# A change to a kernel

A Trainium2 kernel in raw Bass. Each change is traced through the code before it is run; then its result is given, and at the end why.

## The inputs

The reference program's inputs, by name, type and shape:

~~~text
x: float32 [8, 100, 512]
ctx_2048: float32 [8, 361, 512]
L0_attn_proj_in_w: float32 [512, 512]
L0_attn_proj_in_b: float32 [512]
L0_attn_proj_out_w: float32 [512, 512]
L0_attn_proj_out_b: float32 [512]
L0_attn_A: float32 [512, 16]
L0_attn_B_w: float32 [16, 512]
L0_attn_C_w: float32 [512, 16]
L0_attn_D_param: float32 [512]
L0_xattn_ln_w: float32 [512]
L0_xattn_ln_b: float32 [512]
L0_xattn_wq: float32 [2048, 512]
L0_xattn_wq_scale: float32 []
L0_xattn_q_in_scale: float32 [512]
L0_xattn_wqx: float32 [2048, 512]
L0_xattn_wqx_scale: float32 []
L0_xattn_qx_in_scale: float32 [512]
L0_xattn_wk: float32 [1024, 512]
L0_xattn_wk_scale: float32 []
L0_xattn_k_in_scale: float32 [512]
L0_xattn_wv: float32 [1024, 512]
L0_xattn_wv_scale: float32 []
L0_xattn_v_in_scale: float32 [512]
L0_xattn_w_kv_x: float32 [2048, 512]
L0_xattn_qln_w: float32 [128]
L0_xattn_qln_b: float32 [128]
L0_xattn_kln_w: float32 [128]
L0_xattn_kln_b: float32 [128]
L0_xattn_qxln_w: float32 [128]
L0_xattn_qxln_b: float32 [128]
L0_xattn_kxln_w: float32 [128]
L0_xattn_kxln_b: float32 [128]
L0_xattn_wproj: float32 [512, 4096]
L0_xattn_proj_w_scale: float32 []
L0_xattn_proj_in_scale: float32 []
L0_xattn_proj_smooth: float32 [4096]
L0_ffn_w1: float32 [2048, 512]
L0_ffn_b1: float32 [2048]
L0_ffn_w2: float32 [512, 2048]
L0_ffn_b2: float32 [512]
L1_attn_wq: float32 [512, 3072]
L1_attn_wkv_a: float32 [512, 192]
L1_attn_wkv_b: float32 [128, 4096]
L1_attn_wo: float32 [2048, 512]
L1_xattn_q_w: float32 [512, 512]
L1_xattn_q_b: float32 [512]
L1_xattn_k_w: float32 [512, 512]
L1_xattn_k_b: float32 [512]
L1_xattn_v_w: float32 [512, 512]
L1_xattn_v_b: float32 [512]
L1_xattn_k_img_w: float32 [512, 512]
L1_xattn_k_img_b: float32 [512]
L1_xattn_v_img_w: float32 [512, 512]
L1_xattn_v_img_b: float32 [512]
L1_xattn_o_w: float32 [512, 512]
L1_xattn_o_b: float32 [512]
L1_xattn_norm_q_w: float32 [512]
L1_xattn_norm_k_w: float32 [512]
L1_xattn_norm_k_img_w: float32 [512]
L1_ffn_w_gate_up: float32 [4096, 512]
L1_ffn_w_proj: float32 [512, 2048]
~~~

## The kernel

This version passes the check below. Parts that the changes do not touch are left out, as marked.

~~~python
import numpy as np
import concourse.bass as bass
from concourse import mybir
from contextlib import ExitStack
F32 = mybir.dt.float32
BF16 = mybir.dt.bfloat16
F32R = mybir.dt.float32r
I16 = mybir.dt.int16
ACT = mybir.ActivationFunctionType
ALU = mybir.AluOpType
AX_X = mybir.AxisListType.X
P = 128
B, T, D = 8, 100, 512
N = B * T
C = D // P
HALF = N // 2
TC = 361
S = 16
# ... lines 19 to 27 left out
PARAM_AT, _at = {}, 0
for _name, _w in PARAM_WIDTHS.items():
    PARAM_AT[_name] = _at
# ... lines 31 to 42 left out
def layer_norm(nc, core, tag, src, dst, eps, affine=None, fetch=None):
    QUARTER = N // 4
    with ExitStack() as ctx:
        cen = ctx.enter_context(nc.sbuf_tensor(f"{tag}_cen", [P, C, N], F32))
        sq = ctx.enter_context(nc.sbuf_tensor(f"{tag}_sq", [P, C, N], F32))
        std = ctx.enter_context(nc.sbuf_tensor(f"{tag}_std", [P, N], F32))
        spare = ctx.enter_context(nc.sbuf_tensor(f"{tag}_spare", [P, 1], F32))
        mean_ready, cen_ready, sq_ready, var_ready, std_ready, inv_ready, scaled = (core.sem(f"{tag}_{n}") for n in (
# ... lines 51 to 73 left out
        def _(act):
# ... lines 75 to 81 left out
            if affine:
                for i, tok in enumerate(quarters):
                    act.wait_ge(scaled, i + 1)
                    for c in range(C):
                        act.activation(dst[:, c, tok], cen[:, c, tok], ACT.Identity,
                                       scale=core.param(affine[0], c), bias=core.param(affine[1], c))
# ... lines 88 to 98 left out
class HalfNorm:
    def __init__(self, core, tag, src, dst, eps, mean_bank, var_banks, sem=None, row_sums=()):
        self.row_sums = row_sums
        self.core, self.src, self.dst, self.eps = core, src, dst, eps
# ... lines 103 to 170 left out
    def scale(self, dve, u, i):
# ... lines 172 to 179 left out
def mixer_stage(nc, core, a, fetch):
    X = core.X
    with ExitStack() as ctx:
        def sb(name, shape, dt=F32):
            return ctx.enter_context(nc.sbuf_tensor(f"mix_{name}", shape, dt))
# ... lines 185 to 218 left out
        def tokens(halves):
# ... lines 220 to 223 left out
        def _(sp):
# ... lines 225 to 231 left out
            sp.dma_start(core.ident[:, :], a["ident"]).then_inc(sem["ident_in"], 16)
            fetch(sp)
            sp.wait_ge(sem["zeros"], 1)
            for h in range(2):
                sp.wait_ge(sem["acc_ready"], adds_through(max(n for n, (halves, l) in enumerate(lag_groups) if h in halves)))
                for j in range(LAGS):
                    rows = slice(j * S, (j + 1) * S)
# ... lines 239 to 298 left out
            act.dma_start(core.params[:, :], a["params"]).then_inc(sem["params_in"], 16)
# ... lines 300 to 374 left out
        def _(pool):
            pool.memset(moved[:, :], 0.0).then_inc(sem["zeros"], 1)
            for n, (halves, l) in enumerate(lag_groups):
# ... lines 378 to 384 left out
                pool.tensor_tensor(out, out, lagged(prod[:, n % 4, :], halves, m),
                                   ALU.add).then_inc(sem["acc_ready"], 1)
            for n, (h, c) in enumerate(groups[:-1]):
                pool.wait_ge(sem["out_res"], n + 1)
                pool.tensor_tensor(X[:, c, cols(h)], X[:, c, cols(h)], res[:, c, :],
                                   ALU.add).then_inc(sem["out_ready"], 1)
# ... lines 391 to 396 left out
GW = sum(KIND_COLS)
ROUND = 1.5 * 2.0 ** 20
PARTS = 5
# ... lines 400 to 403 left out
CTX_SLOTS = 2
EXPONENT_BITS = 0x7F80
FP8_MIN_NORMAL = 2.0 ** -6
# ... lines 407 to 413 stand in the diff
    units = [(h, n) for h in range(2) for n in range(4)]
    scale_inputs_after = {0: 1, 6: 2, 8: 3, 11: 4, 13: 5, 15: 6, 18: 7}
    scale_weights_after = {1: 1, 2: 2, 4: 3, 5: 4, 7: 5}
    with ExitStack() as ctx:
        def sb(name, shape, dt=F32):
            return ctx.enter_context(nc.sbuf_tensor(f"nq_{name}", shape, dt))
# ... lines 420 to 422 left out
        third = sb("context", [P, C, TC])
# ... lines 424 to 427 left out
        gain, shift, spare = sb("gain", [P, 4, C]), sb("shift", [P, 4, C]), sb("spare", [P, 1])
        stage = sb("stage", [P, STAGES, D])
        last_stage = core.norm_std[0:B, 0:D]
        S_ = {n: core.sem(f"nq_{n}") for n in (
            "x_added", "mean_ready", "cen_ready", "sq_ready", "sq_added", "var_ready", "all_ready", "one_ready", "inv_ready", "lno_ready",
            "one_inv", "ratio", "in_recip", "gains", "scaled", "clip_done", "exponent", "magic", "summed", "quantised",
            "w_sum", "w_mean", "w_scaled", "w_hi", "w_lo", "v_rest", "v_mid", "v_low", "edge", "v_mm", "v_out")}
        v_saved = [core.sem(f"nq_v_saved{r}") for r in range(STAGES)]
        block = ctx.enter_context(nc.Block())
        def half_of(h):
            return slice(h * HALF, (h + 1) * HALF)
        def quarter_of(q):
            return slice(q * QUARTER, (q + 1) * QUARTER)
        def spread(t):
            return t.unsqueeze(1).broadcast_to([P, C, QUARTER])
        def rows_of(u):
            return TILES[V_UNITS[u][1]][1] if u < len(V_UNITS) else B
        @block.sync
        def _(sp):
# ... lines 447 to 453 stand in the diff
                        sp.dma_start(slots[b % 3], a["context"][b + 3]).then_inc(ring_in[b % 3], 16)
                    else:
# ... lines 456 to 462 stand in the diff
        def _(pe):
            def average(bank, h, added, done):
                pe.wait_ge(added, 2 * h + 2)
                pe.matmul(psum[:, bank, 0:HALF], core.avg[:, :], work[:, 0, half_of(h)], start=True, stop=True).then_inc(done, 1)
            def value_unit(u):
                b, i = V_UNITS[u]
                t0, rows = TILES[i]
                if i == 0:
                    pe.wait_ge(ring_in[b % 3], 16 * (b // 3 + 1))
# ... lines 472 to 479 left out
            pe.wait_ge(early_in["values"], 32)
# ... lines 481 to 493 left out
        def _(act):
            def scale_weights(j):
                if j == 0:
                    act.wait_ge(S_["w_mean"], 1)
                if j == PARTS:
                    for k in range(C):
                        last = act.activation(w_raw[:, k, V_COL:V_COL + P], w_raw[:, k, V_COL:V_COL + P], ACT.Copy,
                                              scale=core.param("v_in", k))
# ... lines 502 to 512 left out
            def scale_inputs(j):
# ... lines 514 to 519 left out
                for c in range(C):
                    last = act.activation(work[:, c, half_of(j % 2)], cen[:, c, half_of(h)], ACT.Identity,
                                          scale=gain[:, n, c:c + 1], bias=shift[:, n, c:c + 1])
# ... lines 523 to 594 left out
                dve.tensor_tensor(t, y[:, r], m[:, r], ALU.add).then_inc(S_["summed"], 1)
# ... lines 596 to 646 left out
def grouped_attention(nc, core, a, xqf, xqv, w_raw, weights, kv_raw, o_raw, yf, abs_sums, tern, last_rows_saved,
                      first_contexts, std_rows):
    X, psum, ctxT, nrm, two, v3 = core.X, core.psum, core.ctx, tern.nrm, weights.two, weights.v3
    R2 = TILES[2][1]
    with ExitStack() as ctx:
        def sb(name, shape, dt=F32):
            return ctx.enter_context(nc.sbuf_tensor(f"qa_{name}", shape, dt))
# ... lines 654 to 660 left out
        rows = core.norm_std[0:PARTS, 0:HALF]
# ... lines 662 to 668 left out
        out_scale, spare = sb("out_scale", [P, 1]), sb("spare", [P, 1])
        mx, nm, sums, rsum = sb("mx", [T, 4]), sb("nm", [T, 4]), sb("sums", [T, 4]), sb("rsum", [T, 4])
        prob = sb("prob", [T, 2, TC + T])
        pT = sb("pT", [P, 8, T])
# ... lines 673 to 678 left out
        S_ = {n: core.sem(f"qa_{n}") for n in (
            "measured",
            "w_in", "kv_in", "o_in", "sm_in", "scales",
            "w_sum", "w_mean", "w_scaled", "w_hi", "w_lo", "v_scaled", "v_hi", "v_rest", "v_mid", "v_low",
            "o_hi", "o_lo", "rsm_ready", "row_scale_in",
            "unit_mm", "raw_ready", "sq_ready", "hi_ready", "lo_ready", "var_mm", "rows_std", "inv_ready", "inv_saved", "inv_in",
# ... lines 685 to 765 left out
        def _(pe):
            ident = core.ident
# ... lines 768 to 906 left out
        def _(act):
# ... lines 908 to 941 left out
            def exps(n):
                act.wait_ge(S_["nm_ready"], n + 1)
                for h in range(2):
                    act.activation(prob[:, h, 0:TC], psum[0:T, 6 + h, 0:TC], ACT.Exp, scale=QK_SCALE,
                                   bias=nm[:, h:h + 1], accum_out=sums[:, h:h + 1])
                    last = act.activation(prob[:, h, TC:TC + T], psum[0:T, 6 + h, TC:TC + T], ACT.Exp,
                                          scale=QK_SCALE, bias=nm[:, 2 + h:3 + h], accum_out=sums[:, 2 + h:3 + h])
# ... lines 949 to 1095 left out
                dve.tensor_scalar(nm[:, :], mx[:, :], -QK_SCALE, None, ALU.mult).then_inc(S_["nm_ready"], 1)
# ... lines 1097 to 1270 left out
def ternary_ffn_stage(nc, core, a, tern, early):
    X, psum = core.X, core.psum
    LEAD, nrm, half = 2, tern.nrm, core.half
    with ExitStack() as ctx:
        def sb(name, shape, dt=F32):
            return ctx.enter_context(nc.sbuf_tensor(f"tf_{name}", shape, dt))
# ... lines 1277 to 1281 left out
        spare = sb("spare", [P, 1])
        parts = sb("parts", [P, 2, C, N], F32R)
        S_ = {n: core.sem(f"tf_{n}") for n in (
            "part_hi", "part_lo", "last_mean", "up_low", "down_low", "up_ready", "down_ready", "h_mm", "hid_ready", "hi_ready", "h2_ready", "y_all", "y_out")}
# ... lines 1286 to 1468 left out
def gated_ffn_stage(nc, core, a, w, nrm, scratch):
    X, psum = core.X, core.psum
    with ExitStack() as ctx:
        def sb(name, shape, dt=F32):
            return ctx.enter_context(nc.sbuf_tensor(f"gf_{name}", shape, dt))
# ... lines 1474 to 1477 left out
        sq, ssq, rms = sb("sq", [P, 2, HALF]), sb("ssq", [P, 2, HALF]), sb("rms", [P, 2, HALF])
        scaled = sb("scaled", [P, C, HALF])
        spare = sb("spare", [P, 1])
        S_ = {n: core.sem(f"gf_{n}") for n in (
            "zeroed", "part_hi", "part_lo", "h_mm", "gate_ready", "hid_ready", "hi_ready", "h2_ready", "y_all", "y_out",
            "sq_ready", "ssq_ready", "ssq_mm", "rms_ready", "inv_ready", "scaled_ready", "last_mean", "saved")}
# ... lines 1484 to 1703 left out
NOPE, ROPE, LORA, HEADS = 128, 64, 128, 16
QUADS = HEADS // 4
LA_SCALE = float(1.0 / np.sqrt(NOPE + ROPE))
class LatentEarly:
    def __init__(self, nc, ctx):
        self.both = ctx.enter_context(nc.sbuf_tensor("la_w_both", [P, 2 * C * 2 * P], F32))
# ... lines 1710 to 1712 left out
        self.w_qt = ctx.enter_context(nc.sbuf_tensor("la_w_qt", [P, 4, D], F32))
# ... lines 1714 to 1720 left out
class TernaryEarly:
    LEAD, SLOTS = 3, 8
    def __init__(self, nc, core, w_raw):
        self.core = core
        self.first = w_raw[:, :, :].rearrange("p c o -> p (c o)").rearrange("p (s x) -> p s x", s=self.LEAD)
        self.nrm = HalfNorm(core, "tf_ln", core.X, core.X, 1e-5, (5, 7, 6, None), ((7, 7), (6, 6), (7, 7), (5, 6)),
                            nc.alloc_semaphore, [("mean", 2), ("var", 2)])
        (self.totalled, self.all_sum, self.scale_ready, self.half_ready) = self.sems = tuple(
            nc.alloc_semaphore(f"tf_{n}") for n in ("totalled", "all_sum", "scale_ready", "half_ready"))
# ... lines 1730 to 1738 left out
class LastGated:
    def __init__(self, nc, core, ctx):
# ... lines 1741 to 1743 left out
        self.stored = nc.alloc_semaphore("gf_stored_beside")
        self.image_keys_in, self.context_in = (nc.alloc_semaphore(f"itp_{n}") for n in ("image_keys_in", "first_context_in"))
def latent_attention_stage(nc, core, a, Y, nrm, early, last, scratch, stored):
# ... lines 1747 to 1754 left out
    X, psum = core.X, core.psum
# ... lines 1756 to 1768 left out
    with ExitStack() as ctx:
        def sb(name, shape, dt=F32):
            return ctx.enter_context(nc.sbuf_tensor(f"la_{name}", shape, dt))
        w_a, w_rot, w_qt, w_kt = early.w_a, early.w_rot, early.w_qt, early.w_kt
        w_q, w_vt = sb("w_q", [P, C, 4 * LORA]), sb("w_vt", [P, 4, LORA])
# ... lines 1774 to 1778 left out
        qT, q_rot, oT = core.room[:, 1], sb("q_rot", [P, 2, N]), sb("oT", [P, 4, N])
        by_cos, by_sin = sb("by_cos", [P, 2, HALF]), sb("by_sin", [P, 2, HALF])
        mx, nm, sums, rsum = (sb(x, [T, 2, 4]) for x in ("mx", "nm", "sums", "rsum"))
        prob, pT = sb("prob", [T, 2, 4, T]), sb("pT", [T, 2, 4, T])
        spare = sb("spare", [P, 4])
        raw = sb("gf_raw", [P, 2, 3, D])
        mag, sign, scale = (sb(f"gf_{x}", [P, 2, 3, D], BF16) for x in ("mag", "sign", "scale"))
# ... lines 1786 to 1790 left out
        S_ = {n: core.sem(f"la_{n}") for n in (
            "tables_in", "values_in", "join_mm", "join_out", "lat_t", "lat_s_out", "lat_mm", "lat_out", "krot_parts", "krot_ready", "masks",
            "unit_mm", "act", "dve", "turned", "qrot_ready", "s_mm", "max_done", "nm_ready", "exp_done", "rsum_ready",
            "prob_ready", "pt_mm", "pt_out", "o_mm", "o_out", "proj_mm", "proj_out", "copied",
            "gw_ready", "mag_ready", "sign_ready", "sum_mm", "scale_ready", "big_ready", "big_scale", "what_ready",
            "diff_ready", "made_ready")}
        S_.update(wa_in=early.wa_in, wrot_in=early.wrot_in, keys_in=early.keys_in)
# ... lines 1798 to 1840 left out
        def _(pe):
            ident = core.ident
# ... lines 1843 to 2026 left out
        def _(dve):
# ... lines 2028 to 2032 left out
                dve.tensor_scalar(nm[:, r, :], mx[:, r, :], -LA_SCALE, None, ALU.mult).then_inc(S_["nm_ready"], 1)
# ... lines 2034 to 2069 left out
                dve.tensor_tensor(by_batch(by_cos[:, i, :]), by_batch(raw), four(cos), ALU.mult).then_inc(S_["turned"], 1)
# ... lines 2071 to 2088 left out
            for h in range(2):
                for j in range(2):
                    rows = slice(j * ROPE, (j + 1) * ROPE)
# ... lines 2092 to 2143 left out
        def _(pool):
# ... lines 2145 to 2158 left out
            def quad(g):
                for x in range(4 if g + 1 < QUADS else 3):
# ... lines 2161 to 2164 left out
                    pool.dma_start(scratch[g, x], made[x % 2][:, :, :].rearrange("p u o -> p (u o)").bitcast(F32)).then_inc(stored, 16)
                    if x == 1 or (x == 3 and g + 1 < QUADS):
                        pool.wait_ge(stored, g * 64 + 16 * (x + 1))
            for g in range(QUADS):
                quad(g)
IMG = 257
# ... lines 2171 to 2177 stand in the diff
        v = outer.enter_context(nc.sbuf_tensor("it_v", [P, B, 3, D], F32))
# ... lines 2179 to 2185 stand in the diff
        h = 2 * p + j
        rows = slice((h % 4) * HD, (h % 4 + 1) * HD)
        mm = pe.matmul(psum[0:T, 2 * (p % 2) + j, 0:TC], qn[rows, h // 4, b * T:(b + 1) * T],
                       kT[rows, h // 4, b, :], start=True, stop=True)
    return mm
def image_text_projections(nc, core, a, Y, qn, kT, v, rms, values, early, last, scratch, stored):
    X, psum = core.X, core.psum
    EPS = 1e-5
    RING = 3
    groups = [("k", 0, 0, TC), ("k", 1, 0, TC), ("q", 0, 0, HALF), ("k", 2, 0, TC), ("k", 3, 0, TC), ("q", 1, 0, HALF)] + [
        ("k", b, 0, TC) for b in range(4, B)]
    with ExitStack() as ctx:
        def sb(name, shape, dt=F32):
            return ctx.enter_context(nc.sbuf_tensor(f"itp_{name}", shape, dt))
        w = [sb("w_q", [P, C, D]), early.w_qt, sb("w_kt", [P, C, D])]
        ctxT = sb("context", [P, RING, C, TC])
        sq = early.both[:, 0:C * HALF].rearrange("p (c t) -> p c t", c=C)
# ... lines 2203 to 2209 stand in the diff
        block = ctx.enter_context(nc.Block())
        def half_of(h):
            return slice(h * HALF, (h + 1) * HALF)
        def quarter_of(q):
            return slice(q * QUARTER, (q + 1) * QUARTER)
        def spread(t):
            return t.unsqueeze(1).broadcast_to([P, C, QUARTER])
# ... lines 2217 to 2227 left out
        def _(sp):
# ... lines 2229 to 2234 left out
            sp.dma_start(w[0][:, :, :], a["it_q"]).then_inc(S_["w_q"], 16)
            load_context(2)
            for b in range(B):
# ... lines 2238 to 2244 stand in the diff
        @block.tensor
        def _(pe):
            def mean(h):
                pe.wait_ge(S_["ln_summed"], 2 * h + 2)
                pe.matmul(psum[:, 6 + h, 0:HALF], core.avg[:, :], qn[:, 0, half_of(h)], start=True, stop=True).then_inc(
                    S_["mean_ready"], 1)
            def variance(h):
                pe.wait_ge(S_["sq_added"], 2 * h + 2)
                pe.matmul(psum[:, 6 + h, 0:HALF], core.avg[:, :], qn[:, 0, half_of(h)], start=True, stop=True).then_inc(
                    S_["var_ready"], 1)
            def products(g, c, q, segment):
                x0, x1, wi, _, _ = segment
# ... lines 2257 to 2272 left out
            image, text = segments(groups[0])
# ... lines 2274 to 2304 left out
        def _(act):
            def root(n):
# ... lines 2307 to 2309 left out
                act.activation(rms[:, n % 2, 0:width(groups[n])], psum[:, 4 + n % 2, 0:width(groups[n])], ACT.Sqrt,
                               scale=1.0 / D, bias=core.eps[1e-6]).then_inc(S_["rms_ready"], 1)
# ... lines 2312 to 2341 left out
        def _(pool):
            def between_sums(n):
                pool.wait_ge(S_["sq_summed"], 2 * n + 2)
            for y in range(3):
                between_sums(1 + y // 2)
                pool.tensor_tensor(last.diff[:, y, :], last.what[:, y, :], last.gw[:, y, :], ALU.subtract).then_inc(
                    S_["last_diff"], 1)
            for y in range(3):
                between_sums(2 + (1 + y) // 2)
# ... lines 2351 to 2359 stand in the diff
            def add_rows(h, src, done):
                dve.tensor_tensor(qn[:, 0:2, half_of(h)], src[:, 0:2, half_of(h)], src[:, 2:4, half_of(h)], ALU.add).then_inc(
# ... lines 2362 to 2369 stand in the diff
                dve.tensor_tensor(Y[:, :, quarter_of(q)], Y[:, :, quarter_of(q)], spread(mean), ALU.subtract).then_inc(
                    S_["cen_ready"], 1)
            for h in range(2):
                dve.wait_ge(S_["ln_sq_ready"], 2 * h + 2)
                add_rows(h, qn, S_["sq_added"])
            for h in range(2):
                dve.wait_ge(S_["std_ready"], h + 1)
                dve.reciprocal(std[:, half_of(h)], std[:, half_of(h)]).then_inc(S_["ln_inv_ready"], 1)
                dve.wait_ge(S_["ln_inv_ready"], h + 1)
                for q in (2 * h, 2 * h + 1):
                    dve.tensor_tensor(X[:, :, quarter_of(q)], Y[:, :, quarter_of(q)], spread(std[:, quarter_of(q)]),
                                      ALU.mult).then_inc(S_["ln_normed"], 1)
            for n, g in enumerate(groups):
                dve.wait_ge(S_["sq_ready"], n + 1)
                if n + 1 == len(groups):
                    parts = [sq[:, c, 0:width(g)] for c in range(C)]
                    dve.wait_ge(S_["sq_summed"], 2 * n)
                    dve.tensor_tensor(parts[0], parts[0], parts[1], ALU.add).then_inc(S_["sq_summed"], 1)
                    dve.wait_ge(S_["sq_summed"], 2 * n + 1)
                    dve.tensor_tensor(parts[0], parts[0], parts[2], ALU.add).then_inc(S_["sq_summed"], 1)
                    dve.wait_ge(S_["sq_summed"], 2 * n + 2)
                    dve.wait_ge(S_["sq_ready"], n + 2)
                    dve.tensor_tensor(parts[0], parts[0], parts[3], ALU.add).then_inc(S_["sq_summed"], 1)
                    continue
                for i, terms in enumerate((2, 1)):
# ... lines 2395 to 2397 left out
                    dve.tensor_tensor(into, into, other, ALU.add).then_inc(S_["sq_summed"], 1)
                dve.wait_ge(S_["rms_ready"], n + 1)
                r = rms[:, n % 2, 0:width(g)]
                dve.reciprocal(r, r).then_inc(S_["inv_ready"], 1)
                dve.wait_ge(S_["inv_ready"], n + 1)
                for c in range(C):
                    for x0, x1, _, _, nw in segments(g):
# ... lines 2405 to 2411 stand in the diff
    LAST = B * PAIRS - 1
    AT_ROOT = 400
    turns = {3: 0, 4: 1, 5: 2, 6: 3}
# ... lines 2415 to 2449 stand in the diff
                mm = pair_scores(pe, psum, qn, kT, b, p)
                if b and p in turns:
                    pe.wait_ge(S_["wide_ready"], b)
                    mm = turn_roots(p, turns[p])
# ... lines 2454 to 2485 stand in the diff
            def keep_busy(count):
                for i in range(count):
                    pe.matmul(psum[:, 6 + i % 2, 0:HALF], core.ones[:, :], qn[:, i % C, 0:HALF], start=True, stop=True)
            keep_busy(8)
            for n, (b, p) in enumerate(order):
                pe.wait_ge(S_["exp_done"], n + 1)
                if n + 2 <= LAST:
                    scores(*order[n + 2])
                turn_probs(n, p)
                if n:
                    weigh(*order[n - 1])
            def project(i):
                c, h = i % C, i // C
                if 2 <= i < C:
                    pe.wait_ge(S_["proj_out"], i - 1)
                for k in range(C):
                    mm = pe.matmul(project_bank(i), w_o[:, k, c * P:(c + 1) * P], oT[:, k, h * HALF:(h + 1) * HALF],
                                   start=(k == 0), stop=(k == C - 1))
                mm.then_inc(S_["proj_mm"], 1)
            weigh(B - 1, PAIRS - 1)
            pe.wait_ge(S_["wo_in"], 16)
            pe.wait_ge(S_["o_out"], B // 2)
            project(0)
            pe.wait_ge(S_["wide_ready"], B)
            for p, c in turns.items():
                if p >= 5:
                    pe.wait_ge(S_["r_out"], (B - 1) * C + c - 1)
                turn_roots(p, c).then_inc(S_["s_mm"], 1)
            for i in range(1, C):
                project(i)
            pe.wait_ge(S_["o_out"], B)
            project(C)
            pe.wait_ge(S_["proj_out"], C)
            nrm.mean(pe, 0)
# ... lines 2520 to 2523 left out
        @block.scalar
        def _(act):
            def result_out(b):
# ... lines 2527 to 2535 stand in the diff
                if n >= 2:
                    act.wait_ge(S_["pt_mm"], n - 1)
# ... lines 2538 to 2544 stand in the diff
                    result_out(b - 1)
            result_out(B - 1)
            act.activation(spare[:, :], core.eps[1.0], ACT.Sqrt)
            for i in range(2):
                nrm.square(act, 0, i)
            for i in range(2):
                nrm.root(act, 0, i)
            act.activation(spare[:, :], core.eps[1.0], ACT.Silu)
        @block.vector
# ... lines 2554 to 2578 stand in the diff
                dve.tensor_copy(pT[0:R2, n % 2, 4:6, :],
                                psum[0:R2, 5, 0:2 * T].rearrange("p (i t) -> p i t", t=T)).then_inc(S_["pt_out"], 1)
            def normalise_last(i):
                if i < 2 * C:
                    c = i // 2
                    x0, x1, nw = ((0, IMG, "nki_w"), (IMG, TC, "nk_w"))[i % 2]
                    keys = kT[:, c, B - 1, x0:x1]
                    dve.wait_ge(S_["last_inv"], 1)
                    last = dve.scalar_tensor_tensor(keys, keys, core.param(nw, c), last_rms[:, x0:x1], ALU.mult, ALU.mult)
                    if i == 2 * C - 1:
                        last.then_inc(S_["last_keys"], 1)
            v_b, v_img_b = (core.params[:, PARAM_AT[x]:PARAM_AT[x] + C] for x in ("v_b", "v_img_b"))
            dve.tensor_tensor(vb[:, :], v_b, v_img_b, ALU.add).then_inc(S_["vb_ready"], 1)
            maxima(0)
# ... lines 2593 to 2598 stand in the diff
                normalise_last(n)
                if p == PAIRS - 1:
                    roots(b)
            for i, (p, c) in enumerate(turns.items()):
                dve.wait_ge(S_["s_mm"], LAST + i)
                roots_out(p, c, B - 1)
            def add_out(i):
                c, h = i % C, i // C
                dve.wait_ge(S_["proj_mm"], i + 1)
                xs = X[:, c, h * HALF:(h + 1) * HALF]
                dve.scalar_tensor_tensor(xs, project_bank(i), core.param("o_b", c), xs, ALU.add,
                                         ALU.add).then_inc(S_["proj_out"], 1)
            for i in range(C):
                add_out(i)
            dve.wait_ge(S_["proj_out"], C)
# ... lines 2614 to 2619 left out
            nrm.scale(dve, 0, 0)
            add_out(C + 2)
            nrm.scale(dve, 0, 1)
# ... lines 2623 to 2641 stand in the diff
        core.psum = ctx.enter_context(nc.psum_tensor("psum", [P, 8, 512], F32))
        core.bank = [core.psum[:, i, :] for i in range(8)]
        def sb(name, shape, dt=F32):
            return ctx.enter_context(nc.sbuf_tensor(name, shape, dt))
        core.X = sb("X", [P, C, N])
        core.room, core.norm_std = sb("room", [P, 2, C, N]), sb("norm_std", [P, N])
        core.room_at = lambda at, width: core.room[:, :, :, :].rearrange("p i c t -> p (i c t)")[:, at:at + width]
        core.keep = sb("keep", [P, 4 * HALF], F32R)
        core.params = sb("params", [P, NPARAM])
        core.ident, core.avg = sb("ident", [P, P]), sb("avg", [P, P])
        core.ones = sb("ones", [P, P])
        core.same64 = sb("same64", [P, P], BF16)
        consts = sb("consts", [P, 6])
        core.eps = {1e-5: consts[:, 0:1], 1e-6: consts[:, 1:2], 1.0: consts[:, 2:3],
                    float(np.finfo(np.float32).eps): consts[:, 3:4], -1.0: consts[:, 4:5], 1e-5 * 1e-5: consts[:, 5:6]}
# ... lines 2657 to 2663 stand in the diff
        middle = ctx.enter_context(ExitStack())
        early = LatentEarly(nc, middle)
        lead = middle.enter_context(ExitStack())
        w_raw = lead.enter_context(nc.sbuf_tensor("qa_w_raw", [P, C, GW], F32))
        tern = TernaryEarly(nc, core, w_raw)
        with ExitStack() as front:
            core.ctx = front.enter_context(nc.sbuf_tensor("context", [P, CTX_SLOTS, C, TC], F32))
            kv_raw = early.both[:, 0:2 * C * 256].rearrange("p (s c o) -> p s c o", s=2, c=C)
            o_raw = early.w_qt
            yf = early.w_kt[:, :, :].rearrange("p h l -> p (h l)")[:, 0:4 * T].rearrange("p (j t) -> p j t", t=T)
            w_vi = early.both[:, 0:2 * C * 256].rearrange("p (c o) -> p c o", c=C)
            early_in = {n: nc.alloc_semaphore(f"early_{n}_in") for n in ("values", "weights")}
            early_in["last_rows_saved"] = nc.alloc_semaphore("nq_last_rows_saved")
            early_in["first_contexts"] = [nc.alloc_semaphore(f"qa_first_context{r}") for r in range(CTX_SLOTS)]
            ring_in = [nc.alloc_semaphore(f"nq_context_in{r}") for r in range(CTX_SLOTS + 1)]
            def fetch_early(sp):
                sp.dma_start(w_vi, a["it_vi"]).then_inc(early_in["values"], 16)
                sp.dma_start(o_raw[:, :, :], a["it_vt"]).then_inc(early_in["values"], 16)
                sp.dma_start(w_raw[:, :, :], a["qa_w"][0]).then_inc(early_in["weights"], 16)
                for b in range(CTX_SLOTS):
                    sp.dma_start(core.ctx[:, b], a["context"][b]).then_inc(ring_in[b], 16)
            mixer_stage(nc, core, a, fetch_early)
            core.release()
            xqf = front.enter_context(nc.sbuf_tensor("qa_xqf", [P, 3, C, N], F32R))
            xqv = core.room_at(2 * PARTS * HALF, C * N // 2).bitcast(BF16).rearrange("p (c t) -> p c t", c=C)
# ... lines 2689 to 2695 stand in the diff
            core.release()
            core.held.append(last_rows_saved)
            core.held += first_contexts
            grouped_attention(nc, core, a, xqf, xqv, w_raw, weights, kv_raw, o_raw, yf, abs_sums, tern, last_rows_saved,
# ... lines 2700 to 2704 left out
        with ExitStack() as rest:
            stored = nc.alloc_semaphore("gf_stored")
            Y = core.room[:, 0]
            last = LastGated(nc, core, rest)
            latent_attention_stage(nc, core, a, Y, tern.nrm, early, last, scratch, stored)
            core.release()
# ... lines 2711 to 2717 stand in the diff
            gated_ffn_stage(nc, core, a, w, nrm, scratch)
            core.release()
# ... lines 2720 to 2722 left out
def columns(v):
    v = np.asarray(v)
    return np.broadcast_to(v.reshape(1, 1), (P, 1)) if v.size == 1 else v.reshape(-1, P).T
# ... lines 2726 to 2753 left out
def lay_out(i):
    i = {k: np.asarray(v) for k, v in i.items()}
    l0, l1 = "L0_xattn_", "L1_xattn_"
    src = dict(proj_in_b="L0_attn_proj_in_b", proj_out_b="L0_attn_proj_out_b", D_param="L0_attn_D_param",
# ... lines 2758 to 2765 left out
               nq_w=l1 + "norm_q_w", nk_w=l1 + "norm_k_w", nki_w=l1 + "norm_k_img_w")
    packed = []
    for name in PARAM_WIDTHS:
        cols = columns(i[src[name]])
# ... lines 2770 to 2776 left out
    return dict(
        x=k_major(x.T), params=np.ascontiguousarray(np.concatenate(packed, axis=1)),
        ident=np.eye(P, dtype=np.float32),
# ... lines 2780 to 2810 left out
~~~

## The check

Each version is built for the chip and then run in the instruction-level simulator with its race detector on. The run must end, and the outputs must be finite and agree with the reference within bounds. A version can fail by a data race, a semaphore race, a deadlock, NaN or inf, wrong values, a read of memory that it has not written, or a refusal by the build. The simulator fills memory that was never written with NaN and refuses most reads of bytes that still belong to an earlier tile. The race detector takes semaphore waits and drains, with what follows from them, as order. Queue order serves between TensorE's matmuls and transposes, except in the row-tile case below; on another engine it does not order a compute instruction's write after an earlier compute instruction's read, whatever the distance. It also counts as data races, when nothing orders them, two engines on one PSUM bank and 32-partition quadrant, reads included; two matmuls from different row tiles of one tiling mode into one bank and quadrant; and two Pool instructions in which different Q7 cores both read or both write the same 16 partitions, the cores being counted from each operand's start partition. A wait on an engine's compute instruction covers its earlier compute instructions. Most reads of SBUF or PSUM bytes last written under another tensor's name are refused, padding included.

## Change 1, to the kernel above

~~~diff
--- before.py
+++ after.py
@@ -407,7 +407,7 @@
 TILES = [(0, P), (P, P), (2 * P, TC - 2 * P)]
 QK_SCALE = float(1.0 / np.sqrt(P))
 V_UNITS = [(b, i) for b in range(B) for i in range(3)]
-def norm_quantise_stage(nc, core, a, tokens, w_raw, weights, w_vi, w_vt, early_in, ring_in, values, last_rows):
+def norm_quantise_stage(nc, core, a, tokens, w_raw, weights, w_vi, w_vt, early_in, ring_in, values):
     X, psum = core.X, core.psum
     EPS = 1e-5
     RING, STAGES = 4, 4
@@ -447,7 +447,8 @@
             sp.dma_start(third[:, :, :], a["context"][2]).then_inc(ring_in[2], 16)
             for u, (b, i) in enumerate(V_UNITS):
                 sp.wait_ge(S_["v_out"], u + 1)
-                sp.dma_start(values[b, i, 0:rows_of(u)], stage[0:rows_of(u), u % STAGES, :]).then_inc(v_saved[u % STAGES], 16)
+                first = int(i == 2)
+                sp.dma_start(values[b, i, first:rows_of(u)], stage[first:rows_of(u), u % STAGES, :]).then_inc(v_saved[u % STAGES], 16)
                 if i == 2 and b + 3 != B:
                     sp.wait_ge(S_["edge"], b + 1)
                     if b + 3 < B:
@@ -456,7 +457,7 @@
                         sp.dma_start(slots[b % 3], a["context"][b % 3]).then_inc(early_in["first_contexts"][b % 3], 16)
             u = len(V_UNITS)
             sp.wait_ge(S_["v_out"], u + 1)
-            sp.dma_start(last_rows, last_stage).then_inc(early_in["last_rows_saved"], 16)
+            sp.dma_start(values[:, 2, 0, :], last_stage).then_inc(early_in["last_rows_saved"], 16)
             for r in range(STAGES):
                 sp.wait_ge(v_saved[r], 16 * len(range(r, u, STAGES)))
         @block.tensor
@@ -2171,7 +2172,7 @@
 TXT = TC - IMG
 HD = 32
 IT_SCALE = float(1.0 / np.sqrt(np.float32(HD)))
-def image_text_stage(nc, core, a, Y, values, last_rows, early, nrm, last, scratch, stored):
+def image_text_stage(nc, core, a, Y, values, early, nrm, last, scratch, stored):
     with ExitStack() as outer:
         qn = core.room[:, 1]
         kT = outer.enter_context(nc.sbuf_tensor("it_kT", [P, C, B, TC], F32))
@@ -2179,7 +2180,7 @@
         rms = outer.enter_context(nc.sbuf_tensor("itp_rms", [P, 2, HALF], F32))
         image_text_projections(nc, core, a, Y, qn, kT, v, rms, values, early, last, scratch, stored)
         core.release()
-        image_text_attention(nc, core, a, qn, kT, v, rms[:, 1, 0:TC], last_rows, Y, early, nrm)
+        image_text_attention(nc, core, a, qn, kT, v, rms[:, 1, 0:TC], Y, early, nrm)
         core.release()
 def pair_scores(pe, psum, qn, kT, b, p):
     for j in range(2):
@@ -2203,7 +2204,7 @@
         std = core.norm_std
         spare = sb("spare", [P, 1])
         S_ = {n: core.sem(f"itp_{n}") for n in (
-            "ln_summed", "mean_ready", "cen_ready", "ln_sq_ready", "sq_added", "var_ready", "std_ready", "ln_inv_ready", "ln_normed",
+            "ln_summed", "mean_ready", "cen_ready", "ln_sq_ready", "sq_added", "var_ready", "std_ready", "ln_inv_ready", "ln_normed", "q_scaled",
             "w_q", "w_kt", "v_in", "kq_mm", "kq_out", "sq_ready", "sq_summed",
             "ssq_mm", "rms_ready", "inv_ready", "normed", "last_diff", "last_made")}
         c_in = [core.sem(f"itp_ctx{r}") for r in range(RING)]
@@ -2238,7 +2239,7 @@
                 if b + 3 < B:
                     load_context(b + 3)
                 sp.dma_start(v[:, b, 0:2, :], values[b, 0:2].rearrange("i p o -> p i o")).then_inc(S_["v_in"], 16)
-                sp.dma_start(v[1:TILES[2][1], b, 2, :], values[b, 2, 1:TILES[2][1]]).then_inc(S_["v_in"], 16)
+                sp.dma_start(v[0:TILES[2][1], b, 2, :], values[b, 2, 0:TILES[2][1]]).then_inc(S_["v_in"], 16)
             sp.wait_ge(S_["v_in"], 32 * B)
             sp.wait_ge(stored, 16 * (FC - 2))
             sp.wait_ge(last.stored, 16)
@@ -2351,9 +2352,6 @@
                 pool.wait_ge(S_["last_diff"], y + 1)
                 pool.tensor_tensor(last.made[:, y, :], last.gw[:, y, :], last.diff[:, y, :], ALU.add).then_inc(
                     S_["last_made"], 1)
-            for b in range(0, B, 2):
-                between_sums(4 + b // 4)
-                pool.memset(v[0:1, b:b + 2, 2, :], 0.0)
             pool.wait_ge(S_["last_made"], 3)
         @block.vector
         def _(dve):
@@ -2362,8 +2360,11 @@
                     done, 1)
                 dve.wait_ge(done, 2 * h + 1)
                 dve.tensor_tensor(qn[:, 0, half_of(h)], qn[:, 0, half_of(h)], qn[:, 1, half_of(h)], ALU.add).then_inc(done, 1)
+            nq_w = core.params[:, PARAM_AT["nq_w"]:PARAM_AT["nq_w"] + C]
             for h in range(2):
                 add_rows(h, Y, S_["ln_summed"])
+            dve.tensor_scalar(nq_w, nq_w, IT_SCALE, None, ALU.mult).then_inc(S_["q_scaled"], 1)
+            dve.wait_ge(S_["q_scaled"], 1)
             for q in range(4):
                 dve.wait_ge(S_["mean_ready"], q // 2 + 1)
                 mean = psum[:, 6 + q // 2, (q % 2) * QUARTER:(q % 2 + 1) * QUARTER]
@@ -2405,7 +2406,7 @@
                         last = dve.scalar_tensor_tensor(place(g)[:, c, x0:x1], place(g)[:, c, x0:x1], core.param(nw, c),
                                                         r[:, x0:x1], ALU.mult, ALU.mult)
                 last.then_inc(S_["normed"], 1)
-def image_text_attention(nc, core, a, qn, kT, v, last_rms, last_rows, oT, early, nrm):
+def image_text_attention(nc, core, a, qn, kT, v, last_rms, oT, early, nrm):
     X, psum = core.X, core.psum
     PAIRS = HEADS // 2
     R2 = TILES[2][1]
@@ -2415,35 +2416,32 @@
     with ExitStack() as ctx:
         def sb(name, shape, dt=F32):
             return ctx.enter_context(nc.sbuf_tensor(f"it_{name}", shape, dt))
-        v_last, spare = sb("v_last", [1, B, D]), sb("spare", [P, 1])
+        spare = sb("spare", [P, 1])
         vb = sb("vb", [P, C])
-        mx, nm = sb("mx", [T, 2, 4]), sb("nm", [T, 2, 4])
-        sums, rs = sb("sums", [T, 2, 2, HEADS]), sb("rs", [T, 2, HEADS])
-        rs_wide = sb("rs_wide", [T, 2, HEADS, HD])
+        nm, ratio = sb("nm", [T, 2, 4]), sb("ratio", [T, 2, 2])
+        sums, rs = sb("sums", [T, 2, 2, HEADS]), sb("rs", [T, HEADS])
+        rs_wide = sb("rs_wide", [T, HEADS, HD])
         prob, pT = sb("prob", [T, 2, 2, TC]), sb("pT", [P, 2, 6, T])
-        r_all = sb("r_all", [P, 2, C, T])
+        r_all = sb("r_all", [P, C, T])
         w_o = early.w_qt
-        o_raw = early.both[:, 0:2 * C * T].rearrange("p (i c t) -> p i c t", i=2, c=C)
-        o_sum = early.both[:, 2 * C * T:3 * C * T].rearrange("p (c t) -> p c t", c=C)
+        o_raw = early.both[:, 0:C * T].rearrange("p (c t) -> p c t", c=C)
         S_ = {n: core.sem(f"it_{n}") for n in (
-            "wo_in", "last_in", "vb_ready", "s_mm", "max_done", "nm_ready", "exp_done", "pt_mm", "pt_out", "o_mm",
-            "last_inv", "last_keys", "o_act", "rs_ready", "wide_ready", "r_out", "scaled", "summed", "o_out", "proj_mm", "proj_out")}
+            "wo_in", "vb_ready", "s_mm", "nm_ready", "exp_done", "inv_ready", "ratio_ready", "text_ready",
+            "pt_mm", "pt_out", "o_mm",
+            "last_inv", "last_keys", "o_act", "rs_ready", "wide_ready", "r_out", "scaled", "o_out", "proj_mm", "proj_out")}
         block = ctx.enter_context(nc.Block())
         order = [(b, p) for b in range(B) for p in range(PAIRS)]
         def project_bank(i):
             return psum[:, 4 + i % 2 if i < C else i - C, 0:HALF]
         @block.sync
         def _(sp):
-            sp.dma_start(v_last[0:1, :, :], last_rows.unsqueeze(0)).then_inc(S_["last_in"], 16)
             sp.dma_start(w_o[:, :, :], a["it_o"]).then_inc(S_["wo_in"], 16)
         @block.tensor
         def _(pe):
             ident = core.ident
             def turn_roots(p, c):
-                for seg in range(2):
-                    mm = pe.transpose(psum[:, 2 * (p % 2) + seg, AT_ROOT:AT_ROOT + T],
-                                      rs_wide[:, seg, 4 * c:4 * c + 4, :].rearrange("t h d -> t (h d)"), ident[0:T, 0:T])
-                return mm
+                return pe.transpose(psum[:, 2 * (p % 2), AT_ROOT:AT_ROOT + T],
+                                    rs_wide[:, 4 * c:4 * c + 4, :].rearrange("t h d -> t (h d)"), ident[0:T, 0:T])
             def scores(b, p):
                 if b == B - 1 and p == 0:
                     pe.wait_ge(S_["last_keys"], 1)
@@ -2454,32 +2452,24 @@
                 mm.then_inc(S_["s_mm"], 1)
             def weigh(b, p):
                 pe.wait_ge(S_["pt_out"], b * PAIRS + p + 1)
-                if p == 0 and b == 0:
-                    pe.wait_ge(S_["last_in"], 16)
-                elif p == 0:
+                if p == 0 and b:
                     pe.wait_ge(S_["o_act"], b)
                 c, slot = p // 2, p % 2
-                def pieces(j):
-                    h = 2 * p + j
-                    rows, cols = slice((h % 4) * HD, (h % 4 + 1) * HD), slice(h * HD, (h + 1) * HD)
-                    return psum[rows, 6, c * T:(c + 1) * T], psum[rows, 7, c * T:(c + 1) * T], cols
-                for i in range(2):
+                for i, (t0, keys) in enumerate(TILES):
                     for j in range(2):
-                        img, _, cols = pieces(j)
-                        pe.matmul(img, v[:, b, i, cols], pT[:, slot, 2 * i + j, :], start=(i == 0), stop=False)
-                for j in range(2):
-                    _, txt, cols = pieces(j)
-                    pe.matmul(txt, v[0:R2, b, 2, cols], pT[0:R2, slot, 4 + j, :], start=True, stop=True)
-                for j in range(2):
-                    img, _, cols = pieces(j)
-                    mm = pe.matmul(img, v_last[0:1, b, cols], pT[0:1, slot, 4 + j, :], start=False, stop=True)
+                        h = 2 * p + j
+                        mm = pe.matmul(psum[(h % 4) * HD:(h % 4 + 1) * HD, 6, c * T:(c + 1) * T],
+                                       v[0:keys, b, i, h * HD:(h + 1) * HD], pT[0:keys, slot, 2 * i + j, :],
+                                       start=(i == 0), stop=(i == 2))
                 if p == PAIRS - 1:
                     mm.then_inc(S_["o_mm"], 1)
             def turn_probs(n, p):
                 if n:
                     pe.wait_ge(S_["pt_out"], n)
-                for j in range(2):
-                    for i, (t0, rows) in enumerate(TILES):
+                for i, (t0, rows) in enumerate(TILES):
+                    if i == 2:
+                        pe.wait_ge(S_["text_ready"], n + 1)
+                    for j in range(2):
                         mm = pe.transpose(psum[0:rows, 4 + i // 2, (2 * (i % 2) + j) * T:(2 * (i % 2) + j + 1) * T],
                                           prob[:, p % 2, j, t0:t0 + rows], ident[0:T, 0:T])
                 mm.then_inc(S_["pt_mm"], 1)
@@ -2527,9 +2517,7 @@
                 act.wait_ge(S_["o_mm"], b + 1)
                 if b:
                     act.wait_ge(S_["scaled"], b)
-                for i in range(2):
-                    last = act.activation(o_raw[:, i], psum[:, 6 + i, 0:4 * T].rearrange("p (c t) -> p c t", t=T), ACT.Copy)
-                last.then_inc(S_["o_act"], 1)
+                act.activation(o_raw, psum[:, 6, 0:4 * T].rearrange("p (c t) -> p c t", t=T), ACT.Copy).then_inc(S_["o_act"], 1)
             for n, (b, p) in enumerate(order):
                 r = p % 2
                 act.wait_ge(S_["nm_ready"], n + 1)
@@ -2538,7 +2526,7 @@
                 for j in range(2):
                     for seg, (x0, x1) in enumerate(((0, IMG), (IMG, TC))):
                         at, h = 2 * seg + j, 2 * p + j
-                        last = act.activation(prob[:, r, j, x0:x1], psum[0:T, 2 * r + j, x0:x1], ACT.Exp, scale=IT_SCALE,
+                        last = act.activation(prob[:, r, j, x0:x1], psum[0:T, 2 * r + j, x0:x1], ACT.Exp,
                                               bias=nm[:, r, at:at + 1], accum_out=sums[:, b % 2, seg, h:h + 1])
                 last.then_inc(S_["exp_done"], 1)
                 if p == 1 and b:
@@ -2554,25 +2542,31 @@
         def _(dve):
             def roots_out(p, c, b):
                 if b:
-                    dve.wait_ge(S_["summed"], b)
-                dve.tensor_copy(r_all[:, :, c, :], psum[:, 2 * (p % 2):2 * (p % 2) + 2, AT_ROOT:AT_ROOT + T]).then_inc(
-                    S_["r_out"], 1)
+                    dve.wait_ge(S_["scaled"], b)
+                dve.tensor_copy(r_all[:, c, :], psum[:, 2 * (p % 2), AT_ROOT:AT_ROOT + T]).then_inc(S_["r_out"], 1)
             def maxima(n):
                 b, p = order[n]
                 r = p % 2
                 if n >= 2:
                     dve.wait_ge(S_["s_mm"], n - 1)
-                dve.reduce_max(mx[:, r, 0:2], psum[0:T, 2 * r:2 * r + 2, 0:IMG], AX_X)
-                dve.reduce_max(mx[:, r, 2:4], psum[0:T, 2 * r:2 * r + 2, IMG:TC], AX_X).then_inc(S_["max_done"], 1)
+                dve.reduce_max(nm[:, r, 0:2], psum[0:T, 2 * r:2 * r + 2, 0:IMG], AX_X, negate=True)
+                dve.reduce_max(nm[:, r, 2:4], psum[0:T, 2 * r:2 * r + 2, IMG:TC], AX_X, negate=True).then_inc(S_["nm_ready"], 1)
                 if b and p in turns:
                     roots_out(p, turns[p], b - 1)
-                dve.wait_ge(S_["max_done"], n + 1)
-                dve.tensor_scalar(nm[:, r, :], mx[:, r, :], -IT_SCALE, None, ALU.mult).then_inc(S_["nm_ready"], 1)
+            def ratios(n):
+                b, p = order[n]
+                dve.wait_ge(S_["exp_done"], n + 1)
+                if n >= 2:
+                    dve.wait_ge(S_["text_ready"], n - 1)
+                dve.reciprocal(ratio[:, p % 2, :], sums[:, b % 2, 1, 2 * p:2 * p + 2]).then_inc(S_["inv_ready"], 1)
+                dve.wait_ge(S_["inv_ready"], n + 1)
+                dve.tensor_tensor(ratio[:, p % 2, :], ratio[:, p % 2, :], sums[:, b % 2, 0, 2 * p:2 * p + 2],
+                                  ALU.mult).then_inc(S_["ratio_ready"], 1)
             def roots(b):
                 dve.wait_ge(S_["exp_done"], (b + 1) * PAIRS)
                 if b:
                     dve.wait_ge(S_["wide_ready"], b)
-                dve.reciprocal(rs[:, :, :], sums[:, b % 2]).then_inc(S_["rs_ready"], 1)
+                dve.reciprocal(rs[:, :], sums[:, b % 2, 0]).then_inc(S_["rs_ready"], 1)
             def probs_out(n):
                 dve.wait_ge(S_["pt_mm"], n + 1)
                 dve.tensor_copy(pT[:, n % 2, 0:4, :], psum[:, 4, 0:4 * T].rearrange("p (i t) -> p i t", t=T))
@@ -2593,6 +2587,7 @@
             maxima(1)
             dve.reciprocal(last_rms, last_rms).then_inc(S_["last_inv"], 1)
             for n, (b, p) in enumerate(order):
+                ratios(n)
                 if n + 2 <= LAST:
                     maxima(n + 2)
                 probs_out(n)
@@ -2623,19 +2618,32 @@
             add_out(C + 3)
         @block.gpsimd
         def _(pool):
-            pool.wait_ge(S_["vb_ready"], 1)
-            for b in range(B):
+            def scale_text(n):
+                r = order[n][1] % 2
+                pool.wait_ge(S_["ratio_ready"], n + 1)
+                text = prob[:, r, :, IMG:TC]
+                pool.tensor_tensor(text, text, ratio[:, r, :].unsqueeze(2).broadcast_to([T, 2, TC - IMG]),
+                                   ALU.mult).then_inc(S_["text_ready"], 1)
+            def widen(b):
                 pool.wait_ge(S_["rs_ready"], b + 1)
-                pool.tensor_copy(rs_wide[:, :, :, :], rs[:, :, :].unsqueeze(3).broadcast_to([T, 2, HEADS, HD])).then_inc(
+                pool.tensor_copy(rs_wide[:, :, :], rs[:, :].unsqueeze(2).broadcast_to([T, HEADS, HD])).then_inc(
                     S_["wide_ready"], 1)
+            def finish(b):
                 pool.wait_ge(S_["r_out"], (b + 1) * C)
                 pool.wait_ge(S_["o_act"], b + 1)
-                pool.tensor_tensor(r_all[:, :, :, :], o_raw[:, :, :, :], r_all[:, :, :, :], ALU.mult).then_inc(S_["scaled"], 1)
+                pool.tensor_tensor(r_all[:, :, :], o_raw, r_all[:, :, :], ALU.mult).then_inc(S_["scaled"], 1)
                 pool.wait_ge(S_["scaled"], b + 1)
-                pool.tensor_tensor(o_sum[:, :, :], r_all[:, 0], r_all[:, 1], ALU.add).then_inc(S_["summed"], 1)
-                pool.wait_ge(S_["summed"], b + 1)
-                pool.tensor_tensor(oT[:, :, b * T:(b + 1) * T], o_sum[:, :, :],
+                pool.tensor_tensor(oT[:, :, b * T:(b + 1) * T], r_all[:, :, :],
                                    vb[:, :].unsqueeze(2).broadcast_to([P, C, T]), ALU.add).then_inc(S_["o_out"], 1)
+            pool.wait_ge(S_["vb_ready"], 1)
+            for n, (b, p) in enumerate(order):
+                scale_text(n)
+                if p == 0 and b:
+                    widen(b - 1)
+                if p == 6 and b:
+                    finish(b - 1)
+            widen(B - 1)
+            finish(B - 1)
 def build(nc, a):
     with ExitStack() as ctx:
         core = Core(nc)
@@ -2657,7 +2665,6 @@
         core.param = lambda name, c=0: core.params[:, PARAM_AT[name] + c:PARAM_AT[name] + c + 1]
         scratch = nc.dram_tensor("gf_ternary", (QUADS, 4, P, 3 * D), F32, kind="Internal").ap()
         values = nc.dram_tensor("it_values", (B, 3, P, D), F32, kind="Internal").ap()
-        last_rows = nc.dram_tensor("it_last_rows", (B, D), F32, kind="Internal").ap()
         std_rows = nc.dram_tensor("qa_std_rows", (G * B, PARTS, T), F32, kind="Internal").ap()
         abs_sums = sb("tf_abs_sums", [P, G * B])
         core.total, core.scale, core.half = sb("tf_total", [P, 2]), sb("tf_scale", [P, 2]), sb("tf_half", [P, 4])
@@ -2689,7 +2696,7 @@
             weights = GroupWeights(nc, front)
             def tokens(n):
                 return xqv if n == KINDS.index("v_in") else xqf[:, (0, 1, None, 2)[n]]
-            norm_quantise_stage(nc, core, a, tokens, w_raw, weights, w_vi, o_raw, early_in, ring_in, values, last_rows)
+            norm_quantise_stage(nc, core, a, tokens, w_raw, weights, w_vi, o_raw, early_in, ring_in, values)
             last_rows_saved, first_contexts = early_in.pop("last_rows_saved"), early_in.pop("first_contexts")
             core.held += early_in.values()
             core.held += ring_in
@@ -2711,7 +2718,7 @@
             core.held += [stored, last.stored, last.image_keys_in, last.context_in]
             nrm = HalfNorm(core, "gf_ln", core.X, core.X, 1e-5, (6, 7, 7, 4), ((7, 7), (7, 7), (7, 7), (5, 6)),
                            nc.alloc_semaphore, [("mean", 0), ("var", 0), ("mean", 1), ("var", 1), ("mean", 2), ("var", 2)])
-            image_text_stage(nc, core, a, Y, values, last_rows, early, nrm, last, scratch, stored)
+            image_text_stage(nc, core, a, Y, values, early, nrm, last, scratch, stored)
         middle.close()
         core.held += nrm.sems
         with nc.sbuf_tensor("gf_w", [P, FC - 1, 3, D], F32R) as w:
~~~

### Trace

1. Hunks in order.
- `norm_quantise_stage` loses `last_rows`. The tile-2 store starts at row 1, and `last_stage` goes to `values[:, 2, 0, :]`.
- `image_text_stage` drops `last_rows`.
- Projections: new semaphore `q_scaled`, `v` tile 2 loaded from row 0, Pool memset removed, `nq_w` scaled in place by `IT_SCALE`.
- Attention buffers: `v_last`, `mx`, `o_sum` removed; `ratio` [T,2,2] added; `rs`, `rs_wide`, `r_all`, `o_raw` lose the segment axis. New semaphores `inv_ready`, `ratio_ready`, `text_ready`.
- `turn_roots`: one transpose, into bank 0 or 2.
- `weigh`: one group of three tiles, bank 6 only.
- `turn_probs`: loops swapped, `text_ready` waited before tile 2.
- ScalarE: one copy from bank 6, Exp without `scale`.
- VectorE: negated maxima straight into `nm`, new `ratios`, `roots` on segment 0.
- Pool: `scale_text`, `widen`, `finish` interleaved.
- `build`: `it_last_rows` removed.

2. Rows of `values`. R2 = 361 − 256 = 105. The unit stores write rows 1..104 of tile 2 and the last DMA writes row 0 for all 8 batches, [8, 512] against `core.norm_std[0:B, 0:D]`. The rows are disjoint. Is the write complete before the new load of rows 0..104? It increments `last_rows_saved`, which is passed to `grouped_attention`; the wait there is left out. `v` tile 2 is now filled by one DMA over rows 0..104, and `v_in` still counts 32 per batch, matching `32 * B`. The removed memset took only `between_sums` waits on Pool with it, and nothing later on Pool depended on them.

3. Arithmetic. Token 256 is the last image token (IMG = 257) and sits in row 0 of tile 2. `scale_text` multiplies columns 257..360 by sum_img / sum_txt: `reciprocal` takes segment 1, the multiply segment 0. Dividing the whole by sum_img gives img/sum_img + txt/sum_txt, the old total. `nq_w` scaled by `IT_SCALE` makes the scores pre-scaled, so Exp(s − max) needs no scale. `dve.wait_ge(S_["q_scaled"], 1)` precedes the printed VectorE reads through `core.param(nw, c)`; `segments` is left out. Tiles 0 and 1 cover columns 0..255, which Pool does not touch, so their transposes need no `text_ready`.

4. `negate=True` on `reduce_max` is a new keyword; the Trainium skill does not say how a builder names it, and the verdict does not rest on it.

5. `nm` slot r is now written by the two `reduce_max`. `maxima(n + 2)` overwrites what Exp of step n reads as bias. In the loop `ratios(n)` comes first with `dve.wait_ge(S_["exp_done"], n + 1)`, which covers those reads. For n = 0, `exp_done` ≥ 1 precedes `maxima(2)`; for n = 61, ≥ 62 precedes `maxima(63)`. `nm_ready` rides on the second reduction and covers the first.

6. Banks 0..3, VectorE against ScalarE. This depends on where `nm_ready` is incremented. Before, `maxima` ran: two reductions, then `roots_out`, then the `tensor_scalar` carrying `nm_ready`. An increment on that last instruction covered the `roots_out` copy, so ScalarE began Exp of step n only after VectorE had left banks 2r and 2r+1. Now the order is:
`dve.reduce_max(nm[:, r, 2:4], ...).then_inc(S_["nm_ready"], 1)`, then `if b and p in turns: roots_out(p, turns[p], b - 1)`.
The copy follows the increment.

7. Numbers for the first case. `turns` = {3, 4, 5, 6}, so the first is b = 1, p = 3, n = 11, r = 1. VectorE raises `nm_ready` to 12, then issues `tensor_copy(r_all[:, 0, :], psum[:, 2, 400:500])`, reading bank 2 on all 128 partitions; with b − 1 = 0 no `scaled` wait stands in front. ScalarE passes `act.wait_ge(S_["nm_ready"], 12)` and `act.wait_ge(S_["pt_mm"], 10)` and reads `psum[0:100, 2, 0:257]`, quadrants 0..3 of the same bank. The columns differ, but the Trainium skill, "PSUM — Partial Sum Buffer", states that two engines on one bank and quadrant collide even read against read and at disjoint columns, and the check counts the pair as a data race.

8. Does another wait order the pair? Copy before Exp(11): `nm_ready` 12 comes from the instruction before the copy. `pt_mm` 10 is `turn_probs(9)`, which waits `exp_done` 10, `pt_out` 9 and `text_ready` 10. `pt_out` 9 is `probs_out(8)`, in trip 8, earlier than `maxima(11)` in trip 9. `text_ready` 10 follows `ratio_ready` 10, from `ratios(9)`, also before `maxima(11)`. `result_out(0)` ran after step 9 (p == 1) and waited `o_mm` 1, from `weigh(0, 7)` behind `pt_out` 8. None covers the copy. Exp(11) before the copy: VectorE has waited only `exp_done` ≥ 10 at that point, and Exp(11) increments it to 12. The pair is unordered both ways. It recurs at n = 12 (bank 0), 13 (bank 2), 14 (bank 0), and for each batch to n = 62; there the `scaled` wait, such as ≥ 1 for b = 2, refers to batch 0's Pool work and says nothing about Exp(19).

9. Could a deadlock come earlier? `turn_probs(n)` needs `text_ready` n+1, from `ratio_ready` n+1, from `exp_done` n+1, which is acyclic for steps 0..7. `widen(0)` runs after `scale_text(8)`, `rs_ready` 1 coming from trip 7. PE needs `wide_ready` 1 in `scores(1, 3)`, issued in trip 9, after `text_ready` 9. `finish(0)` follows `scale_text(14)` and waits `r_out` 4, given by `maxima(14)` in trip 12, and `o_act` 1. `result_out(1)` after step 17 needs `scaled` 1, already given. `roots(1)` needs `wide_ready` 1. At the tail `widen(7)` feeds the final `turn_roots`, then `r_out` 32, then `finish(7)`. No cycle appears.

10. `ratio` and `prob`. `ratios(n)` waits `text_ready` n−1, the Pool read of step n−2 in the same slot. Exp(n+2) rewrites `prob` slot r behind `pt_mm` n+1, which follows `text_ready` n+1. Both close.

11. `r_all` has a further gap. `finish(b)` scales it in place, increments `scaled`, then reads it again in the add into `oT`, signalled only by `o_out`. `roots_out` for the next batch waits `scaled` b, not `o_out`. For the copy at n = 19: VectorE has passed `ratios(17)` with `text_ready` 16, that is `scale_text(15)`, issued on Pool after `finish(0)`. A wait on an engine's compute instruction covers its earlier compute instructions, so the add is covered. At the tail `probs_out(63)` follows `text_ready` 64, which covers `finish(6)`.

12. `weigh`. Each head owns one quadrant, (h % 4)·32, and j = 0, 1 take different quadrants, so each `start=True` clears only its own quadrant's bits and the next group there starts after the earlier one closed. All input operands start at partition 0 with 128, 128 and 105 rows. SBUF use shrinks.

13. Weighing. The layout, arithmetic, counts and SBUF reuse close. The one fault is the `roots_out` copy left behind the `nm_ready` increment: VectorE and ScalarE read the same PSUM bank and quadrants with no semaphore path between them on any schedule, first at n = 11 on bank 2. The forecast is a data race reported there.

Verdict before the run: it fails with a data race (chance of passing: 7 in 100).

### Result

The version failed with a data race.

~~~text
PsumBankConflict: PSUM bank conflict (core 0): Activation READ(psum) and the earlier DVE READ(psum) both use PSUM bank 2, partitions 0-31, and nothing orders them: the earlier instruction is DVE instruction #2919 and engine Activation is only synchronized with DVE instructions through #2918.
Prior Instruction I-20245 : DVE TensorCopy out=[dt.float32@it_r_all_set:[[400, 128], [1, 100]]] in=[dt.float32@psum_set+1424:[[4096, 128], [1, 100]]]  update:S[it_r_out]++1
Current Instruction I-19767 : ACT Activation wait:S[it_pt_mm]>=10 out=[dt.float32@it_prob_set+722:[[1444, 100], [1, 257]], dt.float32@it_sums_set+38:[[64, 100], [1, 1]]] in=[dt.float32@psum_set+1024:[[4096, 100], [1, 257]], dt.float32@it_nm_set+4:[[8, 100], [1, 1]], 1, 0] func=ActivationFunctionType.Exp 
~~~

## Trying a fix

Step 7 found it: DVE #2919 is the `roots_out` copy from psum+1424 (bank 2, column 400), and Activation is synchronized only through #2918, the `nm_ready` reduction. An `nm_ready` increment issued after that copy would order Exp(11) behind it. Moving `roots_out` before both reductions supplies it at every turn.

~~~diff
--- before.py
+++ after.py
@@ -2550,8 +2550,8 @@
                 if n >= 2:
                     dve.wait_ge(S_["s_mm"], n - 1)
+                if b and p in turns:
+                    roots_out(p, turns[p], b - 1)
                 dve.reduce_max(nm[:, r, 0:2], psum[0:T, 2 * r:2 * r + 2, 0:IMG], AX_X, negate=True)
                 dve.reduce_max(nm[:, r, 2:4], psum[0:T, 2 * r:2 * r + 2, IMG:TC], AX_X, negate=True).then_inc(S_["nm_ready"], 1)
-                if b and p in turns:
-                    roots_out(p, turns[p], b - 1)
             def ratios(n):
                 b, p = order[n]
~~~

`nm_ready` n+1 now follows the copy, so Exp(n), and through `exp_done` the next scores in that bank, come after it. The `s_mm` wait still precedes the copy. The `scaled` wait now delays the reductions, but at n = 19 it needs `finish(0)`, which depends only on work through step 14, so no cycle forms. Counts and space stay equal. The left-out wait on `last_rows_saved` and a second hidden fault are the remaining risks. Chance of passing: 88 in 100.

The patched version passed the check.

The run confirms that the copy placed before both reductions leaves no reported fault, and that the `scaled` wait in front of them closes no cycle; the patched version was not run on a chip. The patch cures the fault and keeps the whole change. Exp(n) again comes after the copy, as in the passing kernel; the only order added beyond that is that the reductions now queue behind the copy. The try says that the `scaled` wait delays the reductions; it does not. At n = 19 `ratios(17)` has already waited for `text_ready` 16, which Pool gives only after `finish(0)` has raised `scaled` to 1, and the same holds for each later batch. The four tail copies follow the last Exp through `s_mm` and need no mending.

## Why change 1 failed

In the passing kernel `nm_ready` was incremented by the `tensor_scalar` that closed `maxima`, after `roots_out`, so ScalarE's wait covered the copy out of the score bank.

The deciding rule comes from the check and from the Trainium skill, "PSUM — Partial Sum Buffer": two engines on one bank and quadrant collide, even read against read. That page reports a collision error and wrong read data on trn2, so a chip would be harmed wherever the two reads overlap in time (not run).

The trace in hindsight. Steps 6 to 8 decided it, and the run of the failing version bore them out. Step 2 rested on a left-out wait for `last_rows_saved`, step 3 on the left-out `segments`, and step 4 left `negate=True` open. The build accepted the keyword, and the patched version keeps all three places as the change wrote them, so its passing run supports them, though it tested none alone. The trace named no second fault, and none appeared. Step 11 closed the `r_all` gap through `text_ready`; the patched version keeps that path, with `scaled` still the direct wait, and passed.

To carry over. When an instruction that carried a semaphore increment is folded into an earlier one, list every instruction of that engine that stood between the two, since a wait on that increment no longer covers them. For each one look for another path of waits to what the waiting engine does afterwards. Where there is none, compare two engines' PSUM accesses by bank and quadrant, not by columns, reads included, and their SBUF accesses, where both are compute instructions, by the bytes that they read and write.
